# A change to a kernel

A Trainium2 kernel in raw Bass. Each change is traced through the code before it is run; then its result is given, and at the end why.

## The inputs

From the reference program:

~~~python
kernel_name = 'mk_adaln_d1_jaxref_r8_e2aa56'
~~~

The reference program's inputs, by name, type and shape:

~~~text
L0_attn_hidden_states: float32 [16, 256, 128]
L0_attn_Wq: float32 [128, 128]
L0_attn_Wk: float32 [128, 128]
L0_attn_Wv: float32 [128, 128]
L0_attn_Wo: float32 [128, 128]
L0_attn_rel_emb: float32 [32, 16]
L0_ffn_wq: float32 [128, 128]
L0_ffn_wk: float32 [128, 128]
L0_ffn_wv: float32 [128, 128]
L0_ffn_wo: float32 [128, 128]
L0_ffn_w_router: float32 [128, 8]
L0_ffn_wg: float32 [8, 128, 384]
L0_ffn_wu: float32 [8, 128, 384]
L0_ffn_wd: float32 [8, 384, 128]
L0_ffn_g1: float32 [128]
L0_ffn_g2: float32 [128]
L0_c: float32 [16, 128]
L0_wmod: float32 [128, 768]
~~~

## The kernel

This version passes the check below. Parts that the changes do not touch are left out, as marked.

~~~python
from contextlib import ExitStack
import math
import numpy as np
import concourse.bass as bass
from concourse import mybir
F32 = mybir.dt.float32
F16 = mybir.dt.float16
I32, U32 = mybir.dt.int32, mybir.dt.uint32
BF16 = mybir.dt.bfloat16
ALU = mybir.AluOpType
ACT = mybir.ActivationFunctionType
AX = mybir.AxisListType
P = 128
B, S, D = 16, 256, 128
H, HD = 16, 8
KT = S // P
NG, HJ, HR = 4, 2, 32
NX, HID = 8, 384
HC = HID // P
TILE = 2 * P
PARTS = ((0, 10), (10, 16))
N_TILE = [(2 * (e - s) * S + NX * (TILE - 1)) // TILE for s, e in PARTS]
N_X, N_G, N_R, N_O = 3, 3, 4, 3
LOAD = 8
N_WORD = [-(-n // LOAD) for n in N_TILE]
T_MAX = LOAD * max(N_WORD)
NBUCKET, MAXDIST = 32, 128
HALF = P // 2
TOEP = S + P + 3 * HR
FLEN = 512
LN_EPS, RMS_EPS = 1e-5, 1e-6
MASKED = -1e30
NMOD = 6
SA, CA, GA, SB_, CB, GB = range(NMOD)
CF, CF_COLS = {}, 0
# ... lines 36 to 39 left out
CH, CH_COLS = {}, 0
for _n, _w in (("ident", P), ("flip", HR), ("before", P),
               ("pick", HR), ("mask", 2 * 4 * P)):
    CH[_n] = (CH_COLS, CH_COLS + _w)
    CH_COLS += _w
CF_FIRST, CH_FIRST, WA_FIRST = CF["cos"][0], CH["before"][0], 3
WA = ("q1", "k1", "v1", "o1a", "o1b", "q2", "k2", "v2", "o2a", "o2b")
WA_PLAIN = 7
SCORES = {1: [(t, (g,)) for t in range(KT) for g in range(NG)],
          2: [(0, (0, 1)), (0, (2, 3))] + [(1, (g,)) for g in range(NG)]}
PAIRS = {1: [(t, (g,)) for g in range(NG) for t in range(KT)],
         2: [p for r in (0, 2) for p in ((0, (r,)), (0, (r + 1,)), (1, (r, r + 1)))]}
def weights_order(a):
    out = ["e0"]
    for k in range(1, len(PAIRS[a])):
        out += ["e%d" % k, "c%d" % (k - 1)]
    return out + ["c%d" % (len(PAIRS[a]) - 1)]
WEIGHTS = {a: weights_order(a) for a in (1, 2)}
PIECES = []
for _g, _n in enumerate(N_TILE):
    PIECES.append(("tr", _g, 0, 0))
    for _j in range(_n):
        PIECES.append(("gu", _g, _j, 0))
        PIECES.append(("gu", _g, _j, 1))
        if _j + 1 < _n:
            PIECES.append(("tr", _g, _j + 1, 0))
        PIECES.append(("gu", _g, _j, 2))
        if _j:
            PIECES.append(("dn", _g, _j - 1, 0))
    PIECES.append(("dn", _g, _n - 1, 0))
N_PIECES = len(PIECES)
PIECES += [("fi", _g, _i, 0) for _g, (_s, _e) in enumerate(PARTS) for _i in range(_s, _e)]
X, BANKS = 7, (0, 1, 2, 3, 4, 5, 6)
ONE, TWO = 1, 2
SPARE = 1
CHAIN = ("f1", "c1", "b1", "f2", "c2", "b2", "h")
HOP = {"pe": 0.25, "act": 0.08, "dve": 0.08, "pool": 0.08, "sp": 2.4}
GAP = {"pe": 0.0, "act": -0.09, "dve": -0.08, "pool": 0.05, "sp": 0.1}
BUSY, WINDOW, WARM = 0.6, 3.42, 0.215
SHORT = {"var": 0.2, "rank": 0.13}
def each(bank):
    return bank if isinstance(bank, tuple) else (bank,)
class Plan:
    def __init__(self):
        self.ops = {}
    def op(self, key, eng, us, after=(), take=(), give=None, mode=0):
        self.ops[key] = (eng, us, tuple(after), take, give, mode)
        return key
    def chain(self, job, i, last, *steps):
        for name, eng, us, *rest in steps:
            take, give = (rest + [(), None])[:2] if len(rest) < 2 else rest[:2]
            last = self.op((job, i, name), eng, us, [last] if last else [], take, give)
        return last
    def rows(self, a, i, last):
        job = "f%d" % a
        again = self.op((job, i, "again"), "act", 0.7, [(job, i, "hi")])
        for n, us in (("k", 2.1), ("q", 1.05)):
            self.op((job, i, n), "pe", 0.5, [last, again] + ([("c%d" % a, i - 2, "end"), ("c%d" % a, i - 2, "clear")] if i > 1 else []),
                    ONE)
            self.op((job, i, "row." + n), "act", us, [(job, i, n)], (), "mine")
        self.op((job, i, "end"), None, 0.0, [(job, i, "row." + n) for n in ("k", "q")])
    def before(self, job, i):
        return [(job, i - 1, "end")] if i else []
    def f1(self, i):
        if i > 2:
            self.op(("x", i, "load"), "sp", 0.4, [("b1", i - 3, "x1")])
        last = self.op(("f1", i, "centre"), "pe", 0.54, ([("x", i, "load")] if i > 2 else []) + ([("f1", i - 1, "xn")] if i else []), ONE)
        last = self.chain("f1", i, last, ("ss", "dve", 0.75), ("root.n1", "pool", 0.95))
        last = self.op(("f1", i, "xn"), "act", 0.62, [last] + ([("f1", i - 1, "turn")] if i else []), (), "mine")
        last = self.op(("f1", i, "turn"), "pe", 0.28, [last] + self.before("f1", i), ONE)
        last = self.op(("f1", i, "aff"), "act", 0.56, [last] + ([("c1", i - 2, "v")] if i > 1 else []), (), "mine")
        last = self.chain("f1", i, last, ("qk", "pe", 0.9, ONE))
        last = self.op(("f1", i, "hi"), "act", 0.62, [last] + ([("c1", i - 2, "mxrows")] if i > 1 else []))
        last = self.chain("f1", i, last, ("lo", "dve", 0.75, (), "mine"))
        self.rows(1, i, last)
    def f2(self, i):
        last = self.op(("f2", i, "centre"), "pe", 0.54, [("b1", i, "x1")] + (self.before("f2", i) or [("w", 0, 4)])
                       + ([("c2", i - 2, "v"), ("b2", i - 2, "h2")] if i > 1 else []), ONE)
        last = self.chain("f2", i, last, ("ss", "dve", 0.75), ("root.n2", "pool", 0.95), ("xn", "act", 0.62, (), "mine"),
                          ("turn", "pe", 0.28, ONE), ("aff", "act", 0.56, (), "mine"))
        self.op(("f2", i, "qk"), "pe", 0.9, [last], ONE)
        self.chain("f2", i, last, ("sq.r1", "act", 0.42), ("var.r1", "pe", 0.33, ONE), ("v.r1", "dve", 0.16, (), ("f2", i, "var.r1")))
        root = self.op(("f2", i, "root.r1"), "pool", 0.72, [("f2", i, "v.r1")] + ([("c2", i - 2, "vz")] if i > 1 else []))
        self.op(("f2", i, "cos"), "dve", 0.75, [("f2", i, "qk"), root])
        last = self.op(("f2", i, "sin"), "dve", 0.9, [("f2", i, "cos")], (), ("f2", i, "qk"))
        last = self.chain("f2", i, last, ("sum", "pool", 1.3))
        last = self.op(("f2", i, "hi"), "act", 0.62, [last] + ([("c2", i - 2, "mxrows")] if i > 1 else []))
        last = self.chain("f2", i, last, ("lo", "dve", 0.75))
        self.rows(2, i, last)
    def core(self, a, i):
        job, front = "c%d" % a, "f%d" % a
        begin = self.before(job, i) + [(front, i, "end")]
        self.op((job, i, "v"), "pe", 0.5, begin, (X,))
        self.op((job, i, "vz"), "act", 0.5 if a == 1 else 0.8, [(job, i, "v")], (), X)
        last = self.op((job, i, "begin"), None, 0.0, begin)
        for t, (qt, gs) in enumerate(SCORES[a]):
            last = self.op((job, i, "s%d" % t), "pe", 0.44 if a == 1 or len(gs) > 1 else 0.33, [last], TWO, mode=1)
            self.op((job, i, "m%d" % t), "dve", 1.15 if len(gs) == 1 else 1.2, [last], (), (job, i, "s%d" % t))
        last = self.op((job, i, "mx"), "dve", 0.6, [(job, i, "m%d" % t) for t in range(len(SCORES[a]))])
        last = self.op((job, i, "mxrows"), "pe", 0.48, [last], ONE)
        self.op((job, i, "clear"), "pool", 0.2, [last])
        pe = self.op((job, i, "qmax"), "dve", 0.7, [last], (), (job, i, "mxrows"))
        for sid in WEIGHTS[a]:
            k = int(sid[1:])
            if sid[0] == "e":
                pe = self.op((job, i, sid), "pe", 0.44 if a == 1 or len(PAIRS[a][k][1]) > 1 or not PAIRS[a][k][0] else 0.33, [pe], TWO, mode=1)
                self.op((job, i, "x%d" % k), "act", 1.05, [pe] + ([(job, i, "c%d" % (k - 2))] if k > 1 else []), (), (job, i, sid))
            else:
                pe = self.op((job, i, sid), "pe", 0.45, [pe, (job, i, "x%d" % k)] + ([(job, i, "vz")] if not k else []),
                             (X,) if not k else (), mode=2)
        self.op((job, i, "end"), None, 0.0, [pe])
    def back(self, a, i, free):
        job = "b%d" % a
        last = self.op((job, i, "ctx"), "act", 0.60, [("c%d" % a, i, "end")] + self.before(job, i), (), X)
        last = self.chain(job, i, last, ("byq", "dve", 0.62), ("rec", "dve", 0.35), ("byd", "dve", 0.62), ("ctxn", "pool", 1.3))
        return self.op((job, i, "out"), "pe", 0.88, [last] + free, ONE)
    def b1(self, i):
        last = self.back(1, i, [("h", i - 3, "comb")] if i > 2 else [])
        last = self.op(("b1", i, "x1"), "dve", 0.48, [last], (), "mine")
        self.op(("b1", i, "end"), None, 0.0, [last])
    def b2(self, i):
        last = self.back(2, i, [("h", i - 1, "comb")] if i else [])
        last = self.op(("b2", i, "h2"), "dve", 0.42, [last], (), "mine")
        last = self.chain("b2", i, last, ("sq.r2", "act", 0.42), ("var.r2", "pe", 0.45, ONE), ("v.r2", "dve", 0.16, (), "mine"),
                          ("root.r2", "pool", 0.72))
        last = self.op(("b2", i, "spread.r2"), "pe", 0.45, [last] + ([("h", i - 1, "tok")] if i else []), ONE)
        last = self.op(("b2", i, "n.r2"), "dve", 0.48, [last], (), "mine")
        self.op(("b2", i, "end"), None, 0.0, [last])
    def h(self, i):
        last = self.op(("h", i, "tok"), "pe", 0.8, [("b2", i, "end")] + self.before("h", i), ONE)
        last = self.op(("h", i, "rows"), "act", 0.40, [last] + ([("h", i - 2, "end")] if i > 1 else []))
        last = self.op(("h", i, "top"), "dve", 1.9, [last], (), "mine")
        self.op(("h", i, "gap"), "act", 0.25, [last])
        self.op(("h", i, "both"), "pool", 1.3, [last])
        self.op(("h", i, "comb"), "dve", 1.1, [("h", i, "gap")])
        self.op(("h", i, "kept"), "sp", 0.4, [("h", i, "comb")])
        rank = self.op(("h", i, "rank"), "pe", 0.3, [("h", i, "both"), ("h", i, "comb")], ONE)
        last = self.op(("h", i, "slot"), "dve", 1.0 if i + 1 not in [e for _, e in PARTS] else 3.0, [rank], (), "mine")
        for q in range(2 * KT):
            last = self.op(("h", i, "scatter%d" % q), "pool", 1.2, [last] + ([("h", i - 1, "scatter3")] if i and not q else []))
        self.op(("h", i, "end"), None, 2.0, [last])
    def weights(self):
        last = ("f1", 0, "root.n1")
        for n, us in enumerate((2.8, 6.0, 2.8, 6.0, 1.5)):
            last = self.op(("w", 0, n), "pool", us, [last, ("w", 0, "load")])
    def moe(self):
        for k, (kind, g, n, c) in enumerate(PIECES):
            done = sum(N_TILE[:g]) + n
            m = HC * done + c
            key, of = ("moe", k), KIND[kind]
            before = [("moe", k - 1, "pe")] if k not in (0, N_PIECES) else []
            if kind == "tr":
                after = [("h", PARTS[g][1] - 1, "end")] if not n else []
                after += [("moe", of[done - N_X], "pe"), ("moe", of[done - N_X], "to")] if done >= N_X else []
                load = self.op(key + ("sp",), "sp", 1.0, after + ([("moe", of[done - 1], "sp")] if done else []))
                self.op(key + ("pe",), "pe", 0.24, before + [load], ONE)
                self.op(key + ("to",), "dve", 0.12, [load] + ([("moe", KIND["dn"][done - 4], "landed")] if done > 3 else []))
                self.op(key + ("act",), "act", 0.6, [key + ("pe",)] + ([("moe", KIND["gu"][HC * (done - 1) - 1], "pe")]
                                                                       if done > 1 else []), (), "mine")
            elif kind == "gu":
                xt = [("moe", KIND["tr"][done], "act")] if not c else []
                self.op(key + ("pe",), "pe", 0.7 if c or n % LOAD else 1.4, before + xt, ONE)
                self.op(key + ("act",), "act", 0.40, [key + ("pe",)] + ([("moe", of[m - 2], "dve")] if m > 1 else []))
                self.op(key + ("dve",), "dve", 0.92, [key + ("act",)]
                        + ([("moe", KIND["dn"][done - 2], "pe")] if done > 1 else []), (), "mine")
            elif kind == "dn":
                self.op(key + ("pe",), "pe", 1.4, before + [("moe", KIND["gu"][HC * done + c], "dve") for c in range(HC)],
                        ONE)
                last = self.op(key + ("act",), "act", 0.42, [key + ("pe",)] + ([("moe", of[done - 2], "landed")] if done > 1 else []),
                               (), "mine")
                last = self.op(key + ("back0",), "pool", 1.2, [last, ("moe", KIND["tr"][done], "to")])
                last = self.op(key + ("back1",), "pool", 1.2, [last])
                self.op(key + ("landed",), None, 2.0, [last])
            else:
                tiles = sum(N_TILE[:g + 1])
                last = [("moe", KIND["dn"][k], "landed") for k in (tiles - 2, tiles - 1)]
                last += [("moe", KIND["tr"][tiles + 3 + n - PARTS[g][0]], "pe")] if g + 1 < len(PARTS) else []
                self.op(key + ("resid",), "sp", 0.6, [("h", n, "kept")] + ([("moe", of[n - N_R], "out")] if n >= N_R else []))
                load = self.op(key + ("load",), "sp", 0.45, last + ([("moe", of[n - N_G], "dve")] if n >= N_G else []))
                self.op(key + ("act",), "act", 0.42, [load] + ([("moe", of[n - 2], "pe")] if n > 1 else [])
                        + ([("moe", of[n - 1], "act")] if n else []))
                self.op(key + ("dve",), "dve", 0.6, [key + ("act",)] + ([("moe", of[n - 1], "dve")] if n else []))
                self.op(key + ("pe",), "pe", 0.24, before + [key + ("dve",)], ONE)
                self.op(key + ("out",), "dve", 0.48, [key + ("pe",), key + ("resid",)] + ([("moe", of[n - N_O], "sp")] if n >= N_O else []),
                        (), "mine")
                self.op(key + ("sp",), "sp", 0.5, [key + ("out",)])
    def hop(self, a, n):
        eng = self.ops[a][0]
        return 0.0 if eng is None or eng == "pe" == self.ops[n][0] else HOP[eng]
    def run(self):
# ... lines 230 to 263 left out
        def step(key):
            eng, us = self.ops[key][0:2]
            return us + HOP[eng] if eng else us
# ... lines 267 to 276 left out
        def line(key):
            if key[0] == "moe":
                return (3 if key[1] < N_PIECES else 2, -way[key], rank[key])
            return (1 if key[1] else 0, -way[key], rank[key])
        while ready:
# ... lines 282 to 312 left out
            place[k] = t
            end = t
            if eng is not None:
                if eng == "pe" and m != mode:
                    t, mode = t + 0.095, m
                clock[eng] = t + us + GAP[eng]
                end = t + us + HOP[eng]
            if bank is not None:
                bank_of[k] = bank
# ... lines 322 to 332 left out
            if give is not None:
                for b in each(give):
                    free[b] = end
            for n in then.get(k, ()):
                waits[n] -= 1
# ... lines 338 to 340 left out
KIND = {}
for _k, _p in enumerate(PIECES):
    KIND.setdefault(_p[0], []).append(_k)
def schedule():
    p = Plan()
    for i in range(B):
        for job in (p.f1, lambda i: p.core(1, i), p.b1, p.f2, lambda i: p.core(2, i), p.b2, p.h):
            job(i)
    p.op(("w", 0, "load"), None, 30.0)
    p.weights()
    p.moe()
    place, bank_of, held = p.run()
    assert len(place) == len(p.ops) + p.warm
    return place, bank_of, held, p.warm
PLACE, BANK_OF, HELD, N_WARM = schedule()
def due(job, i):
    return lambda name: PLACE[job, i, name]
def weave(streams):
    waiting = [[next(s), n, s] for n, s in enumerate(streams)]
    while waiting:
        first = min(waiting, key=lambda w: w[:2])
        try:
            first[0] = next(first[2])
        except StopIteration:
            waiting.remove(first)
def block_kernel(nc, x_in, cT_in, wmod_in, wa_in, rel_in, onehot_in, wr_in, g_in, wg_in, wu_in, wd_in,
                 cf_in, ch_in, out):
    with ExitStack() as ctx:
        def sb(name, shape, dt=F32):
            return ctx.enter_context(nc.sbuf_tensor(name, shape, dt))
        def sem(name):
            return ctx.enter_context(nc.semaphore(name))
# ... lines 373 to 393 left out
        def from_stage(name, n, dt):
            start = carved[0]
            carved[0] += n * (4 if dt == F32 else 2) // 4
            part = stage[:, start:carved[0]]
            return part if dt == F32 else part.bitcast(dt)
# ... lines 399 to 454 left out
        before = sb("before", [1, T_MAX])
# ... lines 456 to 475 left out
        ps = ctx.enter_context(nc.psum_tensor("ps", [P, 8, 512], F32))
        scratch = nc.dram_tensor("bias_scratch", (2, H, 2 * FLEN), F16, kind="Internal").ap()
        n_rows = [-(-((NX - 1) * (e - s) * S + N_TILE[g] * TILE) // 512) * 512 for g, (s, e) in enumerate(PARTS)]
        kept = nc.dram_tensor("kept", (B, P, S), F32, kind="Internal").ap()
        slot_rows = [nc.dram_tensor("slot_rows%d" % g, (n, D + 1), F32, kind="Internal").ap() for g, n in enumerate(n_rows)]
        unread = sum(N_TILE) * TILE
        eo_rows = nc.dram_tensor("eo_rows", (unread + 2 * B * S, D), F32, kind="Internal").ap()
        eo_items = eo_rows[unread:unread + 2 * B * S, :].rearrange("(n q p) d -> n p q d", n=B, q=2 * KT)
        def cst(name):
            return cf[:, CF[name][0]:CF[name][1]]
        def csth(name):
            return ch[:, CH[name][0]:CH[name][1]]
# ... lines 488 to 490 left out
        W = {n: wa[:, k, :] for k, n in enumerate(WA)}
# ... lines 492 to 507 left out
        def signals(prefix, names):
            return {n: sem(prefix + n) for n in names.split()}
# ... lines 510 to 519 left out
        N_STEP = 12
        def halves(x):
            return x.rearrange("p (k s) -> p k s", k=2)
        def by_head(x):
            return x.rearrange("p (t w h d) -> p t w h d", t=KT, w=2, d=HD)
        def turn(name, t, d, n):
            table = cst(name)[:, t * HD + d:t * HD + d + n]
            return table.unsqueeze(1).to_broadcast([P, 2 * H, n])
        def masks(r, way, c, n):
            return mask[HALF * r:HALF * (r + 1), way, c:c + 1, :].to_broadcast([HALF, n, P])
# ... lines 530 to 560 left out
        def free_bank(eng, *key):
            for before in sorted({h for h in HELD[key] if h and h[0] != "warm"}):
                eng.wait_ge(*given_back(before))
            bank = BANK_OF[key]
            return bank if isinstance(bank, tuple) else ps[:, bank, :]
        def both_of(*key):
            first, second = BANK_OF[key]
            return ps[:, first:second + 1, :]
        def held(*key):
            return ps[:, BANK_OF[key], :]
        def tokens_twice(i):
            tok = held("h", i, "tok")[:, 0:S].rearrange("p (t d) -> p t d", t=KT)
            return tok.unsqueeze(1).to_broadcast([P, 2, KT, D])
        def pe_setup(eng):
            eng.wait_ge(s_rel, 48)
            for k in range(2):
                ins = eng.matmul(ps[0:H, 2 + k, :], rel[:, :], onehot[:, k, :], start=True, stop=True)
            ins.then_inc(su["offsets"], 1)
            eng.wait_ge(su["filled"], 1)
        def pe_mod(eng):
            yield PLACE["f1", 0, "turn"] - 0.001
            eng.wait_ge(s_w, 16 * N_W)
            eng.wait_ge(su["silu"], 3)
            for k in range(NMOD):
                ins = eng.matmul(ps[:, X, k * B:(k + 1) * B], wmod[:, k * D:(k + 1) * D], silu[:, :], start=True, stop=True)
            ins.then_inc(su["mod"], 1)
        def pe_var(eng, pre, job, i, at):
            z = norm[pre]
            yield at("var." + pre)
            bank = free_bank(eng, job, i, "var." + pre)
            eng.wait_ge(z["sq"], i + 1)
            for t in range(KT):
                ins = eng.matmul(bank[:, t:t + 1], sq[pre][:, t * P:(t + 1) * P], ones_d[:, 0:1], start=True, stop=True)
            ins.then_inc(z["var"], 1)
        def pe_norm(eng, pre, job, i, at):
            z = norm[pre]
            yield from pe_var(eng, pre, job, i, at)
            yield at("spread." + pre)
            bank = free_bank(eng, job, i, "spread." + pre)
            eng.wait_ge(z["root"], i + 1)
            for t in range(KT):
                ins = eng.matmul(bank[:, t * P:(t + 1) * P], rstd[pre][:, t:t + 1].to_broadcast([P, P]), ident,
                                 start=True, stop=True)
            ins.then_inc(z["spread"], 1)
        def pe_bias(eng, two, way, g, off):
            for r in range(2):
                half = slice(HALF * r, HALF * (r + 1))
                for c in range(4):
                    n0 = (3 - c) * HR + off
                    eng.matmul(ps[HR * c:HR * (c + 1), two[r], :].rearrange("p (j s) -> p j s", j=2), csth("flip")[half, :],
                               bias_t[half, way, 2 * g:2 * g + 2, n0:n0 + S], start=True, stop=False, skip_group_check=True)
# ... lines 612 to 647 left out
        def pe_project(eng, bank, a, src):
            first = WA.index("q%d" % a)
            for t in range(KT):
                ins = eng.matmul(bank[:, t * S:(t + 1) * S], src[:, t * P:(t + 1) * P], wa[:, first:first + 2, :],
                                 start=True, stop=True)
            return ins
        def pe_heads(eng, a, i, w, flat):
            for g in range(NG):
                for t in range(KT):
                    heads = qk_tok[a][:, i % 2, t, w, 4 * g:4 * g + 4, :].rearrange("p h m -> p (h m)")
                    ins = eng.transpose(flat[:, g * S + t * P:g * S + (t + 1) * P], heads, ident_h)
            return ins
        def pe_spread(eng, a, job, i, at):
            z = att[a]
            for w, n in ((1, "k"), (0, "q")):
                yield at(n)
                flat = free_bank(eng, job, i, n).bitcast(F16)
                if n == "k":
                    eng.wait_ge(z["again"], i + 1)
                    eng.wait_ge(z["lo"], i + 1)
                elif i > 1:
                    eng.wait_ge(z["clear"], i - 1)
                pe_heads(eng, a, i, w, flat).then_inc(z[n + "spread"], 1)
        def pe_centre(eng, a, i, src):
            bank = free_bank(eng, "f%d" % a, i, "centre")
            for t in range(KT):
                ins = eng.matmul(bank[:, t * D:(t + 1) * D], src[:, t * P:(t + 1) * P], cst("centre"), start=True, stop=True)
            ins.then_inc(norm["n%d" % a]["centre"], 1)
        def pe_turn(eng, a, i):
            z = norm["n%d" % a]
            bank = free_bank(eng, "f%d" % a, i, "turn")
            eng.wait_ge(z["n"], i + 1)
            for t in range(KT):
                ins = eng.transpose(bank[:, t * P:(t + 1) * P], xn["n%d" % a][:, t, :], ident)
            ins.then_inc(z["turn"], 1)
# ... lines 683 to 715 left out
        def pe_root(eng, i):
            yield from pe_var(eng, "r1", "f2", i, due("f2", i))
        def pe_values(eng, a, i):
            job, z, src = "c%d" % a, att[a], (hT if a == 1 else hbT)[:, i % 2, :]
            at = due(job, i)
            yield at("v")
            free_bank(eng, job, i, "v")
            eng.wait_ge(z["qk"], i + 1)
            for t in range(KT):
                ins = eng.matmul(ps[:, X, t * P:(t + 1) * P], src[:, t * P:(t + 1) * P], W["v%d" % a], start=True, stop=True)
            ins.then_inc(z["v"], 1)
        def pe_core(eng, a, i):
# ... lines 728 to 744 left out
            for sid in WEIGHTS[a]:
# ... lines 746 to 748 left out
                if sid[0] == "e":
                    two = free_bank(eng, job, i, sid)
                    if k == 0:
                        eng.wait_ge(z["qmax"], i + 1)
                    if a == 1:
                        pe_bias(eng, two, 1, gs[0], P - P * kt)
# ... lines 755 to 770 left out
        def pe_back(eng, a, i, at):
            job, z = "b%d" % a, att[a]
            yield at("out")
            bank = free_bank(eng, job, i, "out")
            if a == 1 and i == 0:
                eng.wait_ge(s_w2, 16 * N_W2)
            eng.wait_ge(z["ctxn"], i + 1)
            eng.matmul(bank[:, 0:S], W["o%da" % a], ctx_sb[a][:, 0, :], start=True, stop=False)
            eng.matmul(bank[:, 0:S], W["o%db" % a], ctx_sb[a][:, 1, :], start=False, stop=True).then_inc(z["o"], 1)
        def pe_b1(eng, i):
            yield from pe_back(eng, 1, i, due("b1", i))
        def pe_b2(eng, i):
            at = due("b2", i)
            yield from pe_back(eng, 2, i, at)
            yield from pe_norm(eng, "r2", "b2", i, at)
        def pe_h(eng, i):
# ... lines 787 to 801 left out
            for t in range(KT):
                dst = flat[:, t * NX:(t + 1) * NX]
                eng.matmul(dst, csth("before"), pair[:, t, :], start=True, stop=False)
                ins = eng.matmul(dst, ones_h[:, :], ahead[:, i + g, :], start=False, stop=(t == 0))
                if t:
# ... lines 807 to 812 left out
        def pe_tiles(eng):
            cols = [None, None]
            for k, (kind, g, n, c) in enumerate(PIECES[:N_PIECES]):
                yield PLACE["moe", k, "pe"]
                bank, done = free_bank(eng, "moe", k, "pe"), tiles_before[g] + n
                if kind == "tr":
                    eng.wait_ge(s_xt[done % N_X], 16 * (done // N_X + 1))
                    flat = bank.bitcast(F16)
                    for half in range(2):
                        for t in range(2):
                            ins = eng.transpose(flat[:, half * S + t * P:half * S + (t + 1) * P],
                                                x_t[:, done % N_X, t, half * D:(half + 1) * D], ident_h)
                    ins.then_inc(moe["tr"], 1)
                elif kind == "gu":
                    if c == 0:
                        eng.wait_ge(moe["sched"], g + 1)
# ... lines 829 to 835 left out
                    for w in range(2):
# ... lines 837 to 839 left out
                        ins = eng.matmul(dst, wgu_lo[:, w, block], x_hi, start=False, stop=True)
                    ins.then_inc(moe["gu"], 1)
                else:
                    eng.wait_ge(moe["hid"], HC * (done + 1))
                    for t in range(2):
                        for b in range(HC):
                            ins = eng.matmul(bank[:, t * P:(t + 1) * P], hid[:, done % 2, b, t * P:(t + 1) * P],
                                             wd[:, bass.ds(cols[done % 2] + b * P, P)], start=(b == 0), stop=(b == HC - 1))
                    ins.then_inc(moe["dn"], 1)
        def pe_final(eng):
            for k, (kind, g, n, c) in enumerate(PIECES[N_PIECES:], N_PIECES):
                yield PLACE["moe", k, "pe"]
                bank = free_bank(eng, "moe", k, "pe")
                eng.wait_ge(moe["acc"], n + 1)
                for t in range(KT):
                    ins = eng.transpose(bank[:, t * P:(t + 1) * P], acc[:, n % 2, t, :], ident)
                ins.then_inc(moe["fin"], 1)
        def pe_warm(eng):
            for n in range(N_WARM):
                yield PLACE["warm", n]
                eng.matmul(free_bank(eng, "warm", n).rearrange("p (k s) -> p k s", k=4), ones_h[:, :],
                           ones_h[:, :].unsqueeze(1).to_broadcast([P, 4, P]), start=True, stop=True)
        def act_setup(eng):
            eng.wait_ge(su["offsets"], 1)
            eng.activation(by_parts[:, 0, :, :], ps[0:H, 2:4, :], ACT.Copy).then_inc(su["by"], 1)
            eng.wait_ge(s_w, 16 * N_W)
            eng.activation(mtmp[:, :, 0], cT[:, :], ACT.Tanh, scale=0.5).then_inc(su["silu"], 1)
            eng.wait_ge(s_w1, 16 * N_W1)
            eng.activation(W["q1"], W["q1"], ACT.Copy, scale=HD ** -0.5).then_inc(su["casts"], 1)
        def act_norm(eng, pre, src, ready, i, place):
            yield place
            eng.wait_ge(ready, i + 1)
            eng.activation(sq[pre][:, :], src, ACT.Square).then_inc(norm[pre]["sq"], 1)
# ... lines 873 to 903 left out
        def act_xn(eng, a, i, at):
            z = norm["n%d" % a]
            yield at("xn")
            eng.wait_ge(z["root"], i + 1)
            if i:
                eng.wait_ge(z["turn"], i)
            for t in range(KT):
                ins = eng.activation(xn["n%d" % a][:, t, :], held("f%d" % a, i, "centre")[:, t * D:(t + 1) * D], ACT.Copy,
                                     scale=rstd["n%d" % a][:, t:t + 1])
            ins.then_inc(z["n"], 1)
# ... lines 914 to 933 left out
        def act_f2(eng, i):
# ... lines 935 to 954 left out
            yield from act_rows(eng, 2, i, at)
        def act_values(eng, a, i):
            z, at = att[a], due("c%d" % a, i)
            yield at("vz")
# ... lines 959 to 974 left out
            ins.then_inc(z["vz"], 1)
        def act_core(eng, a, i):
            z, at = att[a], due("c%d" % a, i)
            for k in range(n_u[a]):
                yield at("x%d" % k)
                eng.wait_ge(z["wscore"], n_u[a] * i + k + 1)
                if k >= 2:
                    eng.wait_ge(z["pv"], n_u[a] * i + k - 1)
                elif i:
                    eng.wait_ge(z["pv"], n_u[a] * i)
                eng.activation(probs[a][:, 2 * (k % 2):2 * (k % 2) + 2, :], both_of("c%d" % a, i, "e%d" % k), ACT.Exp).then_inc(z["exp"], 1)
        def act_back(eng, a, i, at):
            z = att[a]
            yield at("ctx")
            eng.wait_ge(z["pv"], n_u[a] * (i + 1))
            if i:
                eng.wait_ge(z["ctxn"], i)
            eng.activation(ctx_raw[a][:, :, :], ps[:, X, :].rearrange("p (r s) -> p r s", r=2), ACT.Copy).then_inc(z["ctx"], 1)
        def act_b1(eng, i):
            yield from act_back(eng, 1, i, due("b1", i))
        def act_b2(eng, i):
            at = due("b2", i)
            yield from act_back(eng, 2, i, at)
            yield from act_norm(eng, "r2", h2T[:, :], h2_done, i, at("sq.r2"))
        def act_h(eng, i):
            at = due("h", i)
            yield at("rows")
            eng.wait_ge(hand["tok"], i + 1)
            if i >= 2:
                eng.wait_ge(s_rows[i % 2], 64 * (i // 2))
            eng.activation(rows[:, i % 2, :, :, 0:D], tokens_twice(i), ACT.Copy).then_inc(hand["hi"], 1)
            yield at("gap")
            eng.wait_ge(hand["gap"], i + 1)
            eng.activation(gap_e[:, :], gap[:, :], ACT.Exp).then_inc(hand["e"], 1)
        def act_moe(eng):
            for k, (kind, g, n, c) in enumerate(PIECES):
                bank, done = held("moe", k, "pe"), tiles_before[g] + n
                if kind == "tr":
                    yield PLACE["moe", k, "act"]
                    eng.wait_ge(moe["tr"], done + 1)
                    if done >= 2:
                        eng.wait_ge(moe["gu"], HC * (done - 1))
                    eng.activation(xT_t[:, done % 2, :, :], bank.bitcast(F16)[:, 0:2 * S].rearrange("p (k s) -> p k s", k=2),
                                   ACT.Copy).then_inc(moe["xt"], 1)
                elif kind == "gu":
                    yield PLACE["moe", k, "act"]
                    m = HC * done + c
                    eng.wait_ge(moe["gu"], m + 1)
                    if m >= 2:
                        eng.wait_ge(moe["silu"], m - 1)
                    eng.activation(gate_t[:, m % 2, :], bank[:, 0:S], ACT.Tanh, scale=0.5).then_inc(moe["tanh"], 1)
                elif kind == "dn":
                    yield PLACE["moe", k, "act"]
                    eng.wait_ge(moe["dn"], done + 1)
                    if done >= 2:
                        eng.wait_ge(s_eo[done % 2], 32 * (done // 2))
                    eng.activation(eo_t[:, done % 2, :, :], bank[:, 0:S].rearrange("p (t d) -> p t d", t=2),
                                   ACT.Copy).then_inc(moe["eo"], 1)
        def act_first(eng):
            for k, (kind, g, n, c) in enumerate(PIECES[N_PIECES:], N_PIECES):
                yield PLACE["moe", k, "act"]
                eng.wait_ge(s_back[n % N_G], 16 * (n // N_G + 1))
                if n >= 2:
                    eng.wait_ge(moe["fin"], n - 1)
                for t in range(KT):
                    ins = eng.activation(acc[:, n % 2, t, :], eo_g[:, n % N_G, t, :], ACT.Copy, scale=comb[:, n, t, 0:1])
                ins.then_inc(first_done, 1)
        def dve_setup(eng):
            eng.wait_ge(su["by"], 1)
            eng.tensor_tensor(by_parts[:, 1, :, :], ps[0:H, 2:4, :], by_parts[:, 0, :, :], ALU.subtract) \
               .then_inc(su["by"], 1)
            eng.wait_ge(s_w, 16 * N_W)
            eng.wait_ge(su["silu"], 1)
            eng.scalar_tensor_tensor(out=mtmp[:, :, 1], in0=mtmp[:, :, 0], scalar=1.0, in1=cT[:, :],
                                     op0=ALU.add, op1=ALU.mult).then_inc(su["silu"], 1)
            eng.wait_ge(su["silu"], 2)
            eng.tensor_scalar(silu[:, :], mtmp[:, :, 1], 0.5, None, ALU.mult).then_inc(su["silu"], 1)
            eng.wait_ge(su["filled"], 1)
# ... lines 1053 to 1071 left out
        def dve_var(eng, pre, job, eps, i, at):
            yield at("v." + pre)
            eng.wait_ge(norm[pre]["var"], i + 1)
            eng.tensor_scalar(var[pre][:, :], held(job, i, "var." + pre)[:, 0:KT], eps, None, ALU.add).then_inc(norm[pre]["v"], 1)
        def dve_lo(eng, a, src, i, at):
            z, tok = att[a], qk_tok[a][:, i % 2, :, :, :, :]
            yield at("lo")
            eng.wait_ge(z["hi"], i + 1)
            for w, lo in ((0, 2 * HD), (1, HD)):
                ins = eng.tensor_tensor(tok[:, :, w, :, lo:lo + HD], by_head(src)[:, :, w, :, :], tok[:, :, w, :, 0:HD], ALU.subtract)
            ins.then_inc(z["lo"], 1)
        def dve_norm(eng, pre, job, eps, src, mult, dst, i, at):
            z = norm[pre]
            yield from dve_var(eng, pre, job, eps, i, at)
            yield at("n." + pre)
            eng.wait_ge(z["spread"], i + 1)
            eng.scalar_tensor_tensor(out=dst, in0=src, scalar=mult, in1=held(job, i, "spread." + pre)[:, 0:S],
                                     op0=ALU.mult, op1=ALU.mult).then_inc(z["n"], 1)
# ... lines 1090 to 1102 left out
        def dve_f1(eng, i):
            at = due("f1", i)
            yield from dve_ss(eng, 1, i, at)
            yield from dve_lo(eng, 1, held("f1", i, "qk"), i, at)
# ... lines 1107 to 1129 left out
        def dve_core(eng, a, i):
# ... lines 1131 to 1146 left out
            eng.scalar_tensor_tensor(out=slot[:, :, :, 25], in0=row_max[a][:, :, :], scalar=-1.0,
                                     in1=slot[:, :, :, 24], op0=ALU.mult, op1=ALU.subtract).then_inc(z["mxlo"], 1)
            yield at("qmax")
            eng.wait_ge(z["maxt"], i + 1)
            eng.tensor_copy(q_rows[a][:, b, :, :].rearrange("p g s -> p (g s)"),
                            held("c%d" % a, i, "mxrows").bitcast(F16)).then_inc(z["qmax"], 1)
        def dve_back(eng, a, i, at):
            z, job = att[a], "b%d" % a
# ... lines 1155 to 1168 left out
        def dve_b1(eng, i):
            z, at = att[1], due("b1", i)
            yield from dve_back(eng, 1, i, at)
            yield at("x1")
            eng.wait_ge(z["o"], i + 1)
            eng.wait_ge(s_x[i % 3], 16 * (i // 3 + 1))
            if i > 2:
                eng.wait_ge(hand["resid"], i - 2)
            eng.scalar_tensor_tensor(out=x1T[:, i % 3, :], in0=held("b1", i, "out")[:, 0:S], scalar=modT[:, i, GA:GA + 1],
                                     in1=xT[:, i % 3, :], op0=ALU.mult, op1=ALU.add).then_inc(x1_done, 1)
            eng.wait_ge(x1_done, i + 1)
        def dve_b2(eng, i):
            z, at = att[2], due("b2", i)
            yield from dve_back(eng, 2, i, at)
            yield at("h2")
            eng.wait_ge(z["o"], i + 1)
            eng.wait_ge(norm["n2"]["h"], i + 1)
            eng.tensor_tensor(h2T[:, :], hbT[:, i % 2, :], held("b2", i, "out")[:, 0:S], ALU.add).then_inc(h2_done, 1)
            eng.wait_ge(h2_done, i + 1)
            yield from dve_norm(eng, "r2", "b2", RMS_EPS, h2T[:, :], gains[:, 1:2], r2T[:, :], i, at)
# ... lines 1189 to 1248 left out
        def dve_plan(eng, g):
# ... lines 1250 to 1268 left out
            eng.wait_ge(st, at + 8)
            eng.tensor_reduce(before[:, 0:n_t], passed[:, 0:n_t, 0:NX - 1], AX.X, ALU.max).then_inc(st, 1)
            eng.tensor_tensor(digits[:, 0:n_t], expert[:, 0:n_t], cf[0:1, CF["eights"][0]:CF["eights"][0] + n_t],
                              ALU.mult).then_inc(st, 1)
            eng.wait_ge(st, at + 9)
            eng.tensor_tensor(startf[:, 0:n_t], tile, before[:, 0:n_t], ALU.subtract).then_inc(st, 1)
            eng.wait_ge(st, at + 10)
            eng.tensor_reduce(word[:, 0:n_t // 8], digits[:, 0:n_t].rearrange("p (n k) -> p n k", k=8), AX.X,
# ... lines 1277 to 1283 left out
        def dve_tiles(eng):
            for k, (kind, g, n, c) in enumerate(PIECES[:N_PIECES]):
                bank, done = held("moe", k, "pe"), tiles_before[g] + n
                if kind == "gu":
# ... lines 1288 to 1292 left out
                    if c == 0 and done >= 2:
                        eng.wait_ge(moe["dn"], done - 1)
                    eng.wait_ge(moe["silu"], m + 1)
                    eng.scalar_tensor_tensor(out=hid[:, done % 2, c, :], in0=gate_s[:, m % 2, :], scalar=0.5,
                                             in1=bank[:, S:2 * S], op0=ALU.mult, op1=ALU.mult).then_inc(moe["hid"], 1)
        def dve_to(eng):
            for k, (kind, g, n, c) in enumerate(PIECES[:N_PIECES]):
                done = tiles_before[g] + n
                if kind == "tr":
                    yield PLACE["moe", k, "to"]
                    eng.wait_ge(s_xt[done % N_X], 16 * (done // N_X + 1))
                    if done >= 4:
                        eng.wait_ge(s_eo[done % 2], 32 * ((done - 4) // 2 + 1))
                    eng.scalar_tensor_tensor(out=to_t[:, done % 4, :].unsqueeze(2), in0=cst("own").unsqueeze(2),
                                             scalar=float(done * TILE), in1=x_t[:, done % N_X, :, 2 * D:2 * D + 2].bitcast(F32),
                                             op0=ALU.add, op1=ALU.max).then_inc(moe["to"], 1)
        def dve_acc(eng):
            for k, (kind, g, n, c) in enumerate(PIECES[N_PIECES:], N_PIECES):
                yield PLACE["moe", k, "dve"]
                eng.wait_ge(first_done, n + 1)
                for t in range(KT):
                    ins = eng.scalar_tensor_tensor(out=acc[:, n % 2, t, :], in0=eo_g[:, n % N_G, KT + t, :],
                                                   scalar=comb[:, n, t, 1:2], in1=acc[:, n % 2, t, :],
                                                   op0=ALU.mult, op1=ALU.add)
                ins.then_inc(moe["acc"], 1)
        def dve_out(eng):
            for k, (kind, g, n, c) in enumerate(PIECES[N_PIECES:], N_PIECES):
                yield PLACE["moe", k, "out"]
                eng.wait_ge(moe["fin"], n + 1)
                eng.wait_ge(s_resid[n % N_R], 16 * (n // N_R + 1))
                if n >= N_O:
                    eng.wait_ge(s_final[n % N_O], 16 * (n // N_O))
                eng.scalar_tensor_tensor(out=outT[:, n % N_O, :], in0=held("moe", k, "pe")[:, 0:S], scalar=modT[:, n, GB:GB + 1],
                                         in1=resid_b[:, n % N_R, :], op0=ALU.mult, op1=ALU.add).then_inc(moe["out"], 1)
        def pool_fill(eng, a):
            words = qk_tok[a].rearrange("p b t w h m -> p (b t w h) m")
            eng.memset(words[:, :, 3 * HD:4 * HD], 0.0)
            eng.memset(v_pad[a], 0.0).then_inc(zeroed, 1)
            eng.wait_ge(zeroed, a)
            for e in range(2):
                ones = v_pad[a].rearrange("p k (r i c) m -> p (k r) i c m", r=2, i=2)[:, :, e, :, 16 + e]
                ins = eng.memset(ones, 1.0)
            return ins
        def pool_setup(eng):
            eng.memset(ones_d[:, :], 1.0 / D)
            eng.memset(ones_h[:, :], 1.0)
            for a in (1, 2):
                eng.memset(rden[a][:, :, :], 0.0)
            eng.memset(blank, 0.0).then_inc(su["filled"], 1)
            for g, (first, _) in enumerate(PARTS):
                eng.memset(ahead[:, first + g, :], 0.0)
            pool_fill(eng, 1).then_inc(su["filled"], 1)
            eng.wait_ge(s_w, 16 * N_W)
        def pool_moe_weights(eng):
            for k in range(2):
                yield PLACE["w", 0, 2 * k]
                eng.wait_ge(s_moew, 32)
                eng.tensor_copy(wgu_hi[:, k, :], wgu[:, k, :]).then_inc(su["wsplit"], 1)
                yield PLACE["w", 0, 2 * k + 1]
                eng.wait_ge(su["wsplit"], 2 * k + 1)
                eng.tensor_tensor(wgu_lo[:, k, :], wgu[:, k, :], wgu_hi[:, k, :], ALU.subtract).then_inc(su["wsplit"], 1)
            yield PLACE["w", 0, 4]
            eng.wait_ge(su["wsplit"], 4)
            pool_fill(eng, 2).then_inc(su["v2filled"], 1)
        def pool_norm(eng, pre, i, at):
            yield at("root." + pre)
            if pre[0] == "n":
                eng.wait_ge(norm[pre]["ss"], i + 1)
                if i:
                    eng.wait_ge(norm[pre]["n"], i)
                eng.tensor_scalar(var[pre][:, :].unsqueeze(2), moments[pre][:, :, 1:2], LN_EPS, None, ALU.add).then_inc(norm[pre]["v"], 1)
            eng.wait_ge(norm[pre]["v"], i + 1)
            if pre == "r1" and i > 1:
                eng.wait_ge(att[2]["vz"], i - 1)
            eng.tensor_tensor(rstd_r1[:, i % 2, :] if pre == "r1" else rstd[pre][:, :], var[pre][:, :],
                              cst("half").to_broadcast([P, KT]), ALU.pow).then_inc(norm[pre]["root"], 1)
        def pool_core(eng, a, i):
            yield PLACE["c%d" % a, i, "clear"]
            eng.wait_ge(att[a]["maxt"], i + 1)
            eng.memset(qk_tok[a][:, i % 2, :, 0, :, 3 * HD:3 * HD + 2], 0.0).then_inc(att[a]["clear"], 1)
        def pool_f1(eng, i):
            yield from pool_norm(eng, "n1", i, due("f1", i))
        def pool_f2(eng, i):
            at = due("f2", i)
            yield from pool_norm(eng, "n2", i, at)
            yield from pool_norm(eng, "r1", i, at)
            yield at("sum")
            eng.wait_ge(rot_done["cos"], KT * (i + 1))
            eng.wait_ge(rot_done["sin"], i + 1)
            eng.tensor_tensor(rot[:, 0, :], rot[:, 0, :], rot[:, 1, :], ALU.add).then_inc(rot_done["sum"], 1)
        def pool_context(eng, a, i):
            yield PLACE["b%d" % a, i, "ctxn"]
            eng.wait_ge(att[a]["byd"], i + 1)
            eng.tensor_tensor(ctx_sb[a][:, :, :], ctx_raw[a][:, :, :], ctx_sb[a][:, :, :], ALU.mult).then_inc(att[a]["ctxn"], 1)
        def pool_b2(eng, i):
            yield from pool_norm(eng, "r2", i, due("b2", i))
# ... lines 1389 to 1409 left out
        def pool_back(eng):
            for k, (kind, g, n, c) in enumerate(PIECES[:N_PIECES]):
                done = tiles_before[g] + n
                if kind == "dn":
                    for t in range(2):
                        yield PLACE["moe", k, "back%d" % t]
                        if t == 0:
                            eng.wait_ge(moe["eo"], done + 1)
                            eng.wait_ge(moe["to"], done + 1)
                        eng.indirect_dma_start(
                            out=eo_rows, out_offset=bass.IndirectOffsetOnAxis(ap=to_t[:, done % 4, t:t + 1].bitcast(U32), axis=0),
                            in_=eo_t[:, done % 2, t, :], in_offset=None).then_inc(s_eo[done % 2], 16)
# ... lines 1422 to 1448 left out
        def sp_x(eng, i):
            yield PLACE["x", i, "load"]
            eng.wait_ge(x1_done, i - 2)
            eng.dma_start(xT[:, i % 3, :], x_in[i]).then_inc(s_x[i % 3], 16)
        def sp_weights(eng):
            yield 0.0
            eng.dma_start(wgu[:, 0, :], wg_in).then_inc(s_moew, 16)
            eng.dma_start(wgu[:, 1, :], wu_in).then_inc(s_moew, 16)
            eng.dma_start(wd[:, :], wd_in.rearrange("p k d -> p (k d)")).then_inc(s_wd, 16)
        def sp_kept(eng, i):
            yield PLACE["h", i, "kept"]
            eng.wait_ge(hand["resid"], i + 1)
            eng.dma_start(kept[i], resid[:, i % 2, :]).then_inc(s_keep[i % 2], 16)
        def sp_tiles_in(eng):
            for k, (kind, g, n, c) in enumerate(PIECES[:N_PIECES]):
                done = tiles_before[g] + n
                if kind == "tr":
                    yield PLACE["moe", k, "sp"]
                    if n == 0:
# ... lines 1468 to 1473 left out
                    if done >= N_X:
                        eng.wait_ge(moe["tr"], done - N_X + 1)
                        eng.wait_ge(moe["to"], done - N_X + 1)
                    eng.dma_start(x_t[:, done % N_X, :, :].bitcast(F32), slot_rows[g][bass.ds(first, TILE), :].rearrange("(t p) c -> p t c", p=P)) \
                       .then_inc(s_xt[done % N_X], 16)
        def sp_back(eng):
            for k, (kind, g, n, c) in enumerate(PIECES[N_PIECES:], N_PIECES):
                yield PLACE["moe", k, "load"]
                if n == 0:
# ... lines 1483 to 1489 left out
                    eng.wait_ge(moe["acc"], n - N_G + 1)
                eng.dma_start(eo_g[:, n % N_G, :, :], eo_items[n]).then_inc(s_back[n % N_G], 16)
        def sp_resid(eng):
            for k, (kind, g, n, c) in enumerate(PIECES[N_PIECES:], N_PIECES):
                yield PLACE["moe", k, "resid"]
                eng.wait_ge(s_keep[n % 2], 16 * (n // 2 + 1))
                if n >= N_R:
                    eng.wait_ge(moe["out"], n - N_R + 1)
                eng.dma_start(resid_b[:, n % N_R, :], kept[n]).then_inc(s_resid[n % N_R], 16)
        def sp_final(eng):
            for k, (kind, g, n, c) in enumerate(PIECES[N_PIECES:], N_PIECES):
                yield PLACE["moe", k, "sp"]
                eng.wait_ge(moe["out"], n + 1)
                eng.dma_start(out[n], outT[:, n % N_O, :]).then_inc(s_final[n % N_O], 16)
        zeroed = sem("zeroed")
        starts, first_done = sem("starts"), sem("first_done")
        block = ctx.enter_context(nc.Block())
        @block.sync
        def _(eng):
            sp_setup(eng)
            weave([sp_weights(eng), sp_tiles_in(eng), sp_back(eng), sp_resid(eng), sp_final(eng)]
                  + [f(eng, i) for f in (sp_x, sp_kept) for i in range(B) if f is not sp_x or i > 2])
            for k in range(N_O):
                eng.wait_ge(s_final[k], 16 * ((B + N_O - 1 - k) // N_O))
        @block.tensor
        def _(eng):
            pe_setup(eng)
            weave([f(eng, i) for f in (pe_f1, pe_b1, pe_f2, pe_root, pe_b2, pe_h) for i in range(B)] + [pe_mod(eng)]
                  + [f(eng, a, i) for f in (pe_values, pe_core) for a in (1, 2) for i in range(B)] + [pe_tiles(eng), pe_final(eng), pe_warm(eng)])
        @block.scalar
        def _(eng):
            act_setup(eng)
            weave([f(eng, i) for f in (act_f1, act_b1, act_f2, act_b2, act_h) for i in range(B)]
                  + [f(eng, a, i) for f in (act_values, act_core) for a in (1, 2) for i in range(B)] + [act_moe(eng), act_first(eng)])
        @block.vector
        def _(eng):
            dve_setup(eng)
            weave([f(eng, i) for f in (dve_f1, dve_b1, dve_f2, dve_b2, dve_h) for i in range(B)]
                  + [dve_core(eng, a, i) for a in (1, 2) for i in range(B)] + [dve_tiles(eng), dve_to(eng), dve_acc(eng), dve_out(eng), dve_mod(eng)])
        @block.gpsimd
        def _(eng):
            pool_setup(eng)
            weave([f(eng, i) for f in (pool_f1, pool_f2, pool_b2, pool_h) for i in range(B)]
                  + [f(eng, a, i) for f in (pool_core, pool_context) for a in (1, 2) for i in range(B)] + [pool_moe_weights(eng), pool_back(eng)])
def bucket(offset):
    half, exact = NBUCKET // 2, NBUCKET // 4
    a = np.abs(offset)
    large = (np.log(np.maximum(a, 1).astype(np.float32) / np.float32(exact))
             / np.float32(math.log(MAXDIST / exact)) * np.float32(half - exact)).astype(np.int32) + exact
    return (offset > 0) * half + np.where(a < exact, a, np.minimum(large, half - 1))
def constants():
    f32 = np.zeros((P, CF_COLS), np.float32)
    f16 = np.zeros((P, CH_COLS), np.float16)
    def put(name, value):
        f32[:, CF[name][0]:CF[name][1]] = value
    p, n = np.arange(P)[:, None], np.arange(P)[None, :]
    put("ident", np.eye(P))
    put("centre", np.eye(D) - 1.0 / D)
    inv = 1.0 / 10000.0 ** (np.arange(0, HD, 2, dtype=np.float32) / HD)
    freq = np.einsum("i,j->ij", np.arange(S, dtype=np.float32), inv)
    emb = np.concatenate([freq, freq], axis=-1).T
    sign = np.where(np.arange(HD) < HD // 2, -1.0, 1.0)[:, None]
    for name, table in (("cos", np.cos(emb)), ("sin", np.sin(emb) * sign)):
        put(name, table.T.reshape(KT, P, HD).transpose(1, 0, 2).reshape(P, KT * HD))
    km, ko = np.zeros((P, HJ)), np.zeros((P, HJ))
    for j in range(HJ):
        for r in range(2):
# ... lines 1557 to 1570 left out
    f16[:, CH["flip"][0]:CH["flip"][1]] = np.tile(np.eye(HR)[::-1], (4, 1))
    f16[:, CH["before"][0]:CH["before"][1]] = np.triu(np.ones((P, P)), 1)
    pick, mask = np.zeros((P, HR), np.float32), np.zeros((P, 2, 4, P), np.float32)
    for r in range(2):
# ... lines 1575 to 1586 left out
def kernel(**inputs):
# ... lines 1588 to 1590 left out
    def out_rows(w):
        parts = np.zeros((2, P, D), w.dtype)
        for h in range(H):
            r, i, c = h // 8, h // 4 % 2, h % 4
            parts[r, 32 * c + 8 * i:32 * c + 8 * i + HD] = w[HD * h:HD * h + HD]
        return parts
    def swapped(w):
        return w.reshape(D, H, 2, HD // 2)[:, :, ::-1].reshape(D, D)
# ... lines 1599 to 1613 left out
    args = [nc.dram_tensor("in_" + k, a.shape, mybir.dt.from_np(a.dtype), kind="ExternalInput").ap()
            for k, a in arrays.items()]
    out = nc.dram_tensor("out_dram", (B, D, S), F32, kind="ExternalOutput").ap()
# ... lines 1617 to 1620 left out
~~~

## The check

Each version is built for the chip and then run in the instruction-level simulator with its race detector on. The run must end, and the outputs must be finite and agree with the reference within bounds. A version can fail by a data race, a semaphore race, a deadlock, NaN or inf, wrong values, a read of memory that it has not written, or a refusal by the build. The simulator fills memory that was never written with NaN and refuses most reads of bytes that still belong to an earlier tile.

## Change 1, to the kernel above

~~~diff
--- before.py
+++ after.py
@@ -131,14 +131,15 @@
         begin = self.before(job, i) + [(front, i, "end")]
         self.op((job, i, "v"), "pe", 0.5, begin, (X,))
         self.op((job, i, "vz"), "act", 0.5 if a == 1 else 0.8, [(job, i, "v")], (), X)
-        last = self.op((job, i, "begin"), None, 0.0, begin)
+        last = self.op((job, i, "begin"), None, 0.0, ([(job, i - 1, "qmax")] if i else []) + [(front, i, "end")])
         for t, (qt, gs) in enumerate(SCORES[a]):
             last = self.op((job, i, "s%d" % t), "pe", 0.44 if a == 1 or len(gs) > 1 else 0.33, [last], TWO, mode=1)
             self.op((job, i, "m%d" % t), "dve", 1.15 if len(gs) == 1 else 1.2, [last], (), (job, i, "s%d" % t))
         last = self.op((job, i, "mx"), "dve", 0.6, [(job, i, "m%d" % t) for t in range(len(SCORES[a]))])
         last = self.op((job, i, "mxrows"), "pe", 0.48, [last], ONE)
         self.op((job, i, "clear"), "pool", 0.2, [last])
-        pe = self.op((job, i, "qmax"), "dve", 0.7, [last], (), (job, i, "mxrows"))
+        last = self.op((job, i, "qmax"), "dve", 0.7, [last], (), (job, i, "mxrows"))
+        pe = self.op((job, i, "weights"), None, 0.0, [last] + self.before(job, i))
         for sid in WEIGHTS[a]:
             k = int(sid[1:])
             if sid[0] == "e":
@@ -1006,8 +1007,9 @@
             yield at("gap")
             eng.wait_ge(hand["gap"], i + 1)
             eng.activation(gap_e[:, :], gap[:, :], ACT.Exp).then_inc(hand["e"], 1)
-        def act_moe(eng):
-            for k, (kind, g, n, c) in enumerate(PIECES):
+        def act_moe(eng, of):
+            for k in KIND[of]:
+                kind, g, n, c = PIECES[k]
                 bank, done = held("moe", k, "pe"), tiles_before[g] + n
                 if kind == "tr":
                     yield PLACE["moe", k, "act"]
@@ -1520,7 +1522,7 @@
         def _(eng):
             act_setup(eng)
             weave([f(eng, i) for f in (act_f1, act_b1, act_f2, act_b2, act_h) for i in range(B)]
-                  + [f(eng, a, i) for f in (act_values, act_core) for a in (1, 2) for i in range(B)] + [act_moe(eng), act_first(eng)])
+                  + [f(eng, a, i) for f in (act_values, act_core) for a in (1, 2) for i in range(B)] + [act_moe(eng, of) for of in ("tr", "gu", "dn")] + [act_first(eng)])
         @block.vector
         def _(eng):
             dve_setup(eng)
~~~

### Trace

1. Hunks in diff order.
 - `begin` of a core now needs `qmax` of item i-1 instead of `end` of i-1. The front's `end` of item i still stands.
 - `qmax` is bound to `last`, and a zero-time op `weights` joins it to `self.before(job, i)`. It touches the order of the score and weight phases (TWO banks, `row_max`, `q_rows`, `probs`, bank X).
 - `act_moe` takes `of` and loops over `KIND[of]`.
 - The scalar queue weaves three `act_moe` streams, touching `xT_t`, `gate_t`, `eo_t` and the semaphores `xt`, `tanh`, `eo`.

2. First trips of the core. For i=0, `begin` has only the front's end, and `weights` has only `qmax`. For i=1, s0 of item 1 may be placed after `qmax` of item 0, between e/c steps of item 0. e0 of item 1 still follows `("c1", 0, "end")`. The last trip, i=15, has the same shape. `v` keeps the old `begin` list, so v(15) follows the end of core 14.

3. Can scores of i land in a bank that weights of i-1 hold? Each s and e takes TWO from 0..6, and `free_bank` waits on every holder in `HELD[key]` other than a warm-up matmul. X is 7 and outside `BANKS`. The body of `given_back` is left out. Its input is a key, and the keys and counts of s, e and mxrows are unchanged. Scores start groups in their own pair, so they clear no bits in X, where the PV sum of i-1 stays open; the Trainium skill's PSUM page limits a `first_mm` clear to its own bank.

4. Is `row_max[a]`, which has no item index, overwritten early? m0 of item i is placed after s0, hence after `qmax` of i-1, on the same vector queue. `qmax` waits `z["maxt"], i`, whose transpose consumes the slots written from `row_max` through `mxlo`. Thus the reads of `row_max` for i-1 have finished before m0 of i issues. This closes on `eng.wait_ge(z["maxt"], i + 1)`.

5. Does `qmax` of i damage operands of the weights of i-1? The write is `q_rows[a][:, b, :, :]`. Item 1 writes the half not used by item 0. The half's previous reader is item i-2; the row ops wait for `("c%d" % a, i - 2, "end")`, and `begin` needs the rows of i. The `slot` and `clear` targets also carry `i % 2`, and `hi` of i waits on `mxrows` of i-2. The lines building `b` and `slot` in `dve_core` are left out.

6. Counts. `wscore` and `pv` rise only in weight phases, which stay serial: e0(i) depends on end(i-1). For a=1, n_u is presumably 8, the length of PAIRS[1], so x0 of item 1 waits pv 8 and wscore 9; for k=2 it waits pv 8+1=9. `probs` reuse is covered by those waits. Score increments remain ordered by item, since s0(i) follows every s and m of i-1. If `pe_scores` shared a counter with the weights this would break; its lines are left out, while the printed names `wscore` and `pv` belong to weights.

7. `v_pad[a]` is not indexed by item: can vz of i write while PV of i-1 reads? v(i) stays after end(i-1). Matmuls complete in program order by the Trainium skill's TensorE page, and vz follows v. Bank X passes v, vz, c0 and then ctx, all through the planner's take and give.

8. Could the bank plan seize up? A score pair is returned by an m op that needs no bank. e0 and e1 precede c0, and x0 and x1 need no PV, so both pairs are returned even if X is held by the other attention. The holder of X advances by the same argument. `run` is partly left out, but `assert len(place) == len(p.ops) + p.warm` would count the new `weights` op as placed like `begin`.

9. The split of `act_moe`. `KIND` lists each kind in PIECES order, so `done` and m rise by one per trip. With tile 0: tr count 1, gu counts 1,2,3, dn count 1. A middle tile 5: tr waits gu 12, gu m=15 waits silu 14, dn waits `s_eo[1]` 64. Every counter is incremented by one stream only. `fi` gave no work before and has `act_first`.

10. Did the old single stream order anything that is now unguarded? `xT_t` reuse waits `moe["gu"]`, `gate_t` waits `moe["silu"]`, `eo_t` waits `s_eo`. The three buffers are distinct. The plan has the matching edges: `gu` of HC*(done-1)-1, `of[m - 2]` dve, `of[done - 2]` landed. Hence the woven order, sorted by PLACE, follows a dependency order and makes no cycle with the tensor queue.

11. Could two `s_eo` groups of one parity mix? Pool sends tile 7 only after `moe["eo"]` reaches 8, and that activation waited `s_eo[1]` at 96, which is tiles 1, 3 and 5 landed. The split leaves this chain intact. Generator closures take `of` as an argument, so there is no late binding.

12. Weighing: no printed line gives a fault. The riskiest new access is m0 of item i writing `row_max`, closed by the `maxt` wait before `qmax` of i-1. What remains is the left-out lines of `pe_scores` and `given_back`. The forecast is that the version passes.

Verdict before the run: it passes the check (chance of passing: 83 in 100).

### Result

The version passed the check. It also gave the right result on a Trainium2 chip.

## Why change 1 passed

A near version deadlocked:

~~~text
DeadlockException: Deadlock detected!
simulate(): machine quiescent with 6 timeline(s) still parked — deadlock:
  Core 0: PE waits for ACT, ACT waits for PE.
  Core 0: PE is stuck at I-13501 (EventSemaphore, just before kernel.py:659): moe_eo (Sem247) is 6 and must be >= 7. ACT I-21253 (Activation, kernel.py:1032) would add 1, but comes 5 instructions after I-21246, where ACT is stuck; 39 more instructions would add to it.
  Core 0: ACT is stuck at I-21246 (EventSemaphore, just before kernel.py:903): a2_qspread (Sem201) is 13 and must be >= 14. PE I-13519 (Matmult, kernel.py:659) would add 1, but comes 17 instructions after I-13501, where PE is stuck; 2 more instructions would add to it.
[cut]
~~~

From that version to this one:

~~~diff
--- before.py
+++ after.py
@@ -1008,6 +1008,7 @@
             eng.wait_ge(hand["gap"], i + 1)
             eng.activation(gap_e[:, :], gap[:, :], ACT.Exp).then_inc(hand["e"], 1)
-        def act_moe(eng):
-            for k, (kind, g, n, c) in enumerate(PIECES):
+        def act_moe(eng, of):
+            for k in KIND[of]:
+                kind, g, n, c = PIECES[k]
                 bank, done = held("moe", k, "pe"), tiles_before[g] + n
                 if kind == "tr":
@@ -1522,5 +1523,5 @@
             act_setup(eng)
             weave([f(eng, i) for f in (act_f1, act_b1, act_f2, act_b2, act_h) for i in range(B)]
-                  + [f(eng, a, i) for f in (act_values, act_core) for a in (1, 2) for i in range(B)] + [act_moe(eng), act_first(eng)])
+                  + [f(eng, a, i) for f in (act_values, act_core) for a in (1, 2) for i in range(B)] + [act_moe(eng, of) for of in ("tr", "gu", "dn")] + [act_first(eng)])
         @block.vector
         def _(eng):
~~~

`weave` emits whichever stream head has the lowest `PLACE`. That gives an ACT queue in planned order only if the places within each generator rise. In the plan, the `act` ops of `tr`, `gu` and `dn` pieces have no edges that keep them in `PIECES` order: `tr` waits on an earlier `gu`, `gu` on `of[m - 2]`, and `dn` on `of[done - 2]` having landed. One stream over all of `PIECES` can therefore hold an early-placed piece behind a later-placed one.

The near version kept that single stream. PE stood at `moe_eo` 6, needing 7, the activation of the seventh `dn` tile. ACT had it at I-21253, behind I-21246, which needed `a2_qspread` 14. PE would add that at I-13519, after its own stop at I-13501. The named pair is certain. Which earlier piece held the `dn` activation back is not named; likely a `tr` or `gu` piece whose place came later.

The deciding rule comes from the code, and the message supports it. `for k in KIND[of]` with three woven streams lets a `dn` activation go out at its own place. That places rise within each kind is likely from the in-order PE pieces and is borne out by the pass. The kernel before the change also had the single stream; its plan likely happened to give no harmful inversion. The planner edits moved the places.

The trace in hindsight. Steps 9 and 10 decided it, but only in part. Their counts recompute: 12, 14 and 64 for tile 5. Step 10 takes "the woven order, sorted by PLACE" as following from matching edges. Those edges also stood in the near version, which deadlocked; sorting further needs rising places inside every stream, which the trace never tested. Step 12 ranks the `row_max` write as riskiest and misses that the split is what prevents a cycle. Steps 3, 4, 5 and 6 rested partly on left-out lines (`given_back`, the m writes, `b`, `pe_scores`), and step 8 on part of `run`; the pass leaves no fault there under the checker, and the chip run gave the right result.

To carry over. When a planner edit moves places in a kernel that merges generators by their head place, check that each generator yields rising places; matching dependency edges alone do not make the merged queue follow the plan.
